# A change to a kernel

A Trainium2 kernel in raw Bass. Each change is traced through the code before it is run; then its result is given, and at the end why.

## The inputs

From the reference program:

~~~python
kernel_name = 'mk_prb_d1_jaxref_r8_747e66'
_drawn_inputs = setup_inputs
def setup_inputs(seed: int=0):
    np.random.seed(seed)
    _w = jnp.asarray
    def _L0_attn_setup():
        import jax, jax.numpy as jnp
        import numpy as np
        D_MODEL = 128
        NUM_HEADS = 16
        D_K = D_MODEL // NUM_HEADS
        BATCH, SEQ = (2, 256)
        key = jax.random.key(seed)
        k = jax.random.split(key, 5)
        std = np.sqrt(2.0 / (D_MODEL + D_MODEL)).astype(np.float32)
        return {'x': jax.random.normal(k[0], (BATCH, SEQ, D_MODEL), dtype=jnp.float32), 'WQ': jax.random.normal(k[1], (D_MODEL, D_MODEL), dtype=jnp.float32) * std, 'WK': jax.random.normal(k[2], (D_MODEL, D_MODEL), dtype=jnp.float32) * std, 'WV': jax.random.normal(k[3], (D_MODEL, D_MODEL), dtype=jnp.float32) * std, 'WO': jax.random.normal(k[4], (D_MODEL, D_MODEL), dtype=jnp.float32) * std}
    _L0_attn_in = _L0_attn_setup()
    def _L0_ffn_setup():
        import jax, jax.numpy as jnp
        import numpy as np
        FEATURES = 128
        D_IN = 128
        def fp8_gemm_optimized(x, input_scale, kernel, kernel_scale):
            s_in = input_scale[0]
            s_k = kernel_scale[0]
            x_q = (x.astype(jnp.float32) / s_in).astype(jnp.float8_e4m3fn)
            k_q = (kernel.astype(jnp.float32) / s_k).astype(jnp.float8_e4m3fn)
            y = jnp.dot(x_q.astype(jnp.float32), k_q.astype(jnp.float32), preferred_element_type=jnp.float32)
            return y * (s_in * s_k)
        key = jax.random.key(seed)
        kx, kk, kb = jax.random.split(key, 3)
        x = jax.random.normal(kx, (4, 1024, D_IN), dtype=jnp.float32)
        limit = np.sqrt(6.0 / (D_IN + FEATURES)).astype(np.float32)
        kernel = jax.random.uniform(kk, (D_IN, FEATURES), dtype=jnp.float32, minval=-limit, maxval=limit).astype(jnp.bfloat16)
        input_scale = jnp.ones((1,), dtype=jnp.float32)
        kernel_scale = jnp.ones((1,), dtype=jnp.float32)
        bias = jnp.zeros((FEATURES,), dtype=jnp.bfloat16)
        return {'x': x, 'kernel': kernel, 'input_scale': input_scale, 'kernel_scale': kernel_scale, 'bias': bias}
    _L0_ffn_in = _L0_ffn_setup()
    _d = {'L0_attn_x': _L0_attn_in['x'], 'L0_attn_WQ': _L0_attn_in['WQ'], 'L0_attn_WK': _L0_attn_in['WK'], 'L0_attn_WV': _L0_attn_in['WV'], 'L0_attn_WO': _L0_attn_in['WO'], 'L0_ffn_kernel': _L0_ffn_in['kernel'], 'L0_ffn_input_scale': _L0_ffn_in['input_scale'], 'L0_ffn_kernel_scale': _L0_ffn_in['kernel_scale'], 'L0_ffn_bias': _L0_ffn_in['bias']}
    _x0 = _d['L0_attn_x']
    _d['L0_attn_x'] = jax.random.normal(jax.random.fold_in(jax.random.key(seed), 1), (2, 1024, 128), dtype=_x0.dtype)
    del _x0
    return _d
def setup_inputs(seed=0):
    import zlib
    import numpy as np
    out = dict(_drawn_inputs(seed))
    spreads = {'L0_ffn_bias': (0.0, 0.1)}
    factors = {}
    for name, (base, spread) in spreads.items():
        noise = np.random.default_rng([zlib.crc32(name.encode()), seed]).standard_normal(out[name].shape)
        drawn = base * np.exp(spread * noise) if base else spread * noise
        out[name] = jnp.asarray(drawn.astype(out[name].dtype))
    for name, factor in factors.items():
        out[name] = (out[name] * factor).astype(out[name].dtype)
    return out
~~~

## The kernel

This version passes the check below. Parts that the changes do not touch are left out, as marked.

~~~python
import concourse.bass as bass
from concourse import mybir
from contextlib import ExitStack
fp32 = mybir.dt.float32
bf16 = mybir.dt.bfloat16
fp8 = mybir.dt.float8e4
u32 = mybir.dt.uint32
ALU = mybir.AluOpType
ACT = mybir.ActivationFunctionType
AX = mybir.AxisListType
B, S, D = 2, 1024, 128
H = 16
DK = D // H
J = 4
GB = H // J
NG = B * GB
T = S // 128
C = 512
NC = S // C
TC = C // 128
NP = 3
SPLIT_ROWS = NP * NP * DK
PAD_ROWS = 96
MAX_ROWS = PAD_ROWS + NP
VW = 32
MASKED = -3.0e38
EPS = 1e-5
SCALE = float(DK) ** -0.5
BF16_ONES = 1.0019378662109375
FP8_TOP = 240.0
OVERFLOW = 7.3e35
P_RING = 6
FX = B * S // NG
FIRST = 4
A_FIRST = 2
S_RING = 2
A_RING = 3
UNUSED = A_RING + 1
def score_steps():
    steps = []
    for c in range(NC):
        first = TC * c
        for kb in range(first + 1):
            for pair in range(2):
                steps.append((c, [(C * n, 2 * pair + n, kb, 0, C, kb == first) for n in range(2)]))
        for pair in range(2):
            steps.append((c, [p for n in range(2) for p in (
                (C * n, 2 * pair + n, first + 1, 128, 384, True),
                (C * n + 384, 2 * pair + n, first + 3, 384, 128, True))]))
        steps.append((c, [(256 * j, j, first + 2, 256, 256, True) for j in range(J)]))
    return steps
def max_units():
    units = []
    for pair in (0, 2):
        for j in (pair, pair + 1):
            units.append((0, [(0, j, 3, 0, 4, True, None)]))
        for j in (pair, pair + 1):
            units.append((0, [(0, j, 2, 0, 3, True, None), (384, j, 0, 0, 1, True, None)]))
        units.append((0, [(256 * n, pair + n, 1, 0, 2, True, None) for n in range(2)]))
    for pair in (0, 2):
        for j in (pair, pair + 1):
            for i in range(4, 8):
                units.append((1, [(0, j, i, 0, 4, False, 0)]))
            units.append((1, [(0, j, 7, 4, 4, True, 1)]))
            units.append((1, [(0, j, 6, 4, 3, True, 1), (384, j, 4, 4, 1, True, 1)]))
        units.append((1, [(256 * n, pair + n, 5, 4, 2, True, 1) for n in range(2)]))
    return units
STEPS = score_steps()
MASKED_STEPS = [n for n, (_, pieces) in enumerate(STEPS) if pieces[0][5]]
NSTEP = len(STEPS)
UNITS = max_units()
N0 = sum(c == 0 for c, _ in UNITS)
TURN = "turn"
TURN_AFTER = NP + 3
RING = UNITS[:N0 + TURN_AFTER] + [(TURN, 0)] + [*UNITS[N0 + TURN_AFTER:], (TURN, 1)]
RING_ADD = -len(RING) % A_RING
NR = len(RING) + RING_ADD
Q0_FREE = sum(c == 0 for c, _ in STEPS)
K0_FREE = Q0_FREE + 2 * TC
VALUES = {}
_s = 0
while _s < NSTEP:
    _n = 1 if _s + 1 == NSTEP or STEPS[_s + 1][0] != STEPS[_s][0] else 2
    VALUES[_s + _n - 1 + 2] = list(range(_s, _s + _n))
    _s += _n
O0_DONE = Q0_FREE - 1 + 2
def values_place(place):
    return place if place < NSTEP + 2 else place - NSTEP
def value_pieces(place):
    return sorted(((step, p) for step in VALUES.get(place, []) for p in STEPS[step][1]),
                  key=lambda e: (e[1][2], e[0], e[1][1]))
def spread_units():
    spots, at = [], 0
    for place in range(A_FIRST, NSTEP + A_FIRST):
        at += sum(piece[4] for piece in STEPS[place % NSTEP][1])
        spots.append((at, (place, 0)))
        for m, (_, piece) in enumerate(value_pieces(values_place(place))):
            at += piece[4] * PV_COST
            spots.append((at, (place, m + 1)))
    need = [TURN_COST if unit[0] == TURN else sum(128 * p[4] + 64 for p in unit[1]) for unit in RING]
    where, spent = {}, 0
    for n in range(len(RING)):
        due = at * SPAN * spent / sum(need)
        where.setdefault(min(spot for spot in spots if spot[0] >= due)[1], []).append(n)
        spent += need[n]
    return where
PV_COST = 1.25
TURN_COST = 800
SPAN = 1.0
SPREAD = spread_units()
def attention_kernel(nc, x, wq, wk, wv, wo, wf, s_in, s_k, bias, out):
    ctx = ExitStack()
    with ctx:
        def sb(name, shape, dt):
            return ctx.enter_context(nc.sbuf_tensor(name, shape, dt))
        def sem(name):
            return ctx.enter_context(nc.semaphore(name))
        parts_dram = nc.dram_tensor("parts_dram", (2, NC, NG, DK, NP, J, C), bf16, kind="Internal").ap()
        raw_dram = nc.dram_tensor("raw_dram", (NG, 128, S), fp32, kind="Internal").ap()
# ... lines 120 to 134 left out
        identf = sb("identf", [128, 128], fp32)
        ident = sb("ident", [128, 128], bf16)
        mask_qk = sb("mask_qk", [128, C], bf16)
        xnT = sb("xnT", [128, B * S], fp32)
        parts = sb("parts", [128, 2, NP, B * S], bf16)
        rest = sb("rest", [128, 2, C], fp32)
        qk1 = sb("qk1", [128, 2, S], fp32)
        v_all = sb("v_all", [128, NG, T, 32], fp32)
        xq = sb("xq", [128, B * S], bf16)
        kq = sb("kq", [128, D], bf16)
# ... lines 145 to 153 left out
        probs = sb("probs", [128, P_RING, 2 * C], fp32)
        part_min = sb("part_min", [128, J * TC, 2], fp32)
        unused = sb("unused", [128, UNUSED, 2, C], bf16)
        neg_max = sb("neg_max", [128, NC, J * TC], fp32)
        max_rest = sb("max_rest", [128, NC, J * TC], fp32)
        max_parts = sb("max_parts", [128, NC, 128], bf16)
        max_turned = sb("max_turned", [NP * J * TC, NC, 128], bf16)
        raw_sb = sb("raw_sb", [128, NC, C], fp32)
        att = sb("att", [128, NC * B, C], fp32)
# ... lines 163 to 166 left out
        ps = ctx.enter_context(nc.psum_tensor("ps", [128, 8, C], fp32))
# ... lines 168 to 178 left out
        std_ready = sem("std_ready")
        eps_set = sem("eps_set")
        xn_ready = sem("xn_ready")
        turned = sem("turned")
# ... lines 183 to 206 left out
        raw_stored = [sem(f"raw_stored{c}") for c in range(NC)]
        bank_ready = sem("bank_ready")
        bank_free = sem("bank_free")
        max_ready = sem("max_ready")
        max_chain = sem("max_chain")
        max_rows = [sem(f"max_rows{c}") for c in range(NC)]
        factors_ready = sem("factors_ready")
        quantised = sem("quantised")
# ... lines 215 to 227 left out
        NLOOP = (NG - 2) // 2
        def turned_view(bank):
            return bank[:, 0:64].bitcast(bf16)
        def store_part(eng, t, b, c, p, done):
            eng.dma_start(parts_dram[t, c, b * GB:(b + 1) * GB, :, p, :, :].rearrange("g d j t -> (g d) j t"),
                          parts[:, t, p, b * S + c * C:b * S + (c + 1) * C]).then_inc(done, 16)
        @block.sync
        def _(sp):
# ... lines 236 to 245 left out
            sp.dma_start(w_sb[:, 3, :], wo).then_inc(f_loaded, 16)
            def load_rows(G, s, c, what):
                for r in range(NP):
                    o = NP * DK * r
                    if "q" in what:
                        sp.dma_start(qr[o:o + NP * DK, s, c, :, :],
                                     parts_dram[0, c, G].rearrange("d p j t -> (d p) j t")).then_inc(rows_loaded[s][c], 16)
                    if "k" in what:
                        sp.dma_start(kr[o:o + NP * DK, s, c, :, :].rearrange("a j t -> a (j t)"),
                                     parts_dram[1, c, G, :, r].rearrange("d j t -> d (j t)").unsqueeze(1)
                                     .broadcast_to([DK, NP, J * C])).then_inc(rows_loaded[s][c], 16)
            def store_raw(G, c, done):
                sp.wait_ge(out_free, done + 1)
                sp.dma_start(raw_dram[G, :, c * C:(c + 1) * C], raw_sb[:, c, :]).then_inc(raw_stored[c], 16)
            def store_max_rows(G, s, c):
                sp.wait_ge(bank_free, A_RING + NR * G + (RING.index((TURN, 0)) + 1 if c == 0 else NR))
                sp.dma_start(qr[PAD_ROWS:PAD_ROWS + NP, s, c, :, :].rearrange("p j t -> p (j t)"),
                             max_turned[:, c, :]).then_inc(max_rows[c], 16)
            def group(G, s, loads, maxima):
                if loads:
                    sp.wait_ge(scores_ready, NSTEP * G + Q0_FREE)
                    load_rows(G + 2, s, 0, "q")
                store_raw(G, 0, NC * G + 1)
                if maxima:
                    store_max_rows(G + 1, 1 - s, 0)
                if loads:
                    sp.wait_ge(scores_ready, NSTEP * G + K0_FREE)
                    load_rows(G + 2, s, 0, "k")
                if loads:
                    sp.wait_ge(scores_ready, NSTEP * (G + 1))
                    load_rows(G + 2, s, 1, "qk")
                store_raw(G, 1, NC * G + 2)
                if maxima:
                    store_max_rows(G + 1, 1 - s, 1)
            for t in range(2):
# ... lines 281 to 290 left out
            for t in range(2):
                for p in range(NP):
                    if p < 2:
                        sp.wait_ge((qk1_ready, middle_ready)[p], (2 * (NC - 1) + t + 1, t + 1)[p])
                    else:
                        sp.wait_ge(low_ready, t + 1)
                    for c in range(NC):
# ... lines 298 to 300 left out
            with sp.Fori(0, NLOOP) as it:
                for s in range(2):
                    group(2 * it + s, s, True, True)
            group(NG - 2, 0, False, True)
            def load_att(b, c):
                src = raw_dram[b * GB:(b + 1) * GB, :, c * C:(c + 1) * C].rearrange("g (j r) t -> (g j) r t", j=J)
                n = b * NC + c
                sp.dma_start(att[:, n, :], src[:, 0:DK, :]).then_inc(att_loaded[n], 16)
                sp.dma_start(sums[:, n, :], src[:, DK:2 * DK, :]).then_inc(att_loaded[n], 16)
            for c in range(NC):
                sp.wait_ge(raw_stored[c], 16 * (GB + 1))
                load_att(0, c)
            store_raw(NG - 1, 0, NC * (NG - 1) + 1)
            sp.wait_ge(raw_stored[0], 16 * (NG + 1))
            load_att(1, 0)
            def store_out(n):
                sp.wait_ge(y_out_ready, n + 1)
                b, c = divmod(n, NC)
                sp.dma_start(out_tiles[b, :, c * TC:(c + 1) * TC, :], y_out[:, n, :, :]).then_inc(out_stored, 16)
            store_out(0)
            store_out(1)
            store_raw(NG - 1, 1, NC * NG)
            sp.wait_ge(raw_stored[1], 16 * (NG + 1))
            load_att(1, 1)
            store_out(2)
# ... lines 326 to 328 left out
        def _(pool):
# ... lines 330 to 336 left out
            pool.wait_ge(consts, 1)
            pool.tensor_copy(ident[:], identf[:]).then_inc(consts, 1)
            pool.wait_ge(consts, 3)
            pool.memset(kr[64:128].rearrange("p s c j t -> p (s c j t)").bitcast(fp32), BF16_ONES).then_inc(rows_set, 1)
# ... lines 341 to 344 left out
            def quantise(src, dst, n):
                w = src.shape[1]
                pool.tensor_scalar(f_a[:, 0:w], src, half_inverse[:, n:n + 1], FP8_TOP, ALU.mult, ALU.min)
                pool.drain()
                pool.tensor_scalar(f_a[:, 0:w], f_a[:, 0:w], -FP8_TOP, None, ALU.max)
                pool.drain()
                pool.tensor_copy(f8_big[:, 0:w], f_a[:, 0:w], saturate=False)
                pool.drain()
                pool.tensor_copy(f_c[:, 0:w], f8_big[:, 0:w])
                pool.drain()
                pool.tensor_scalar(f_b[:, 0:w], f_c[:, 0:w], -0.5, 0.5, ALU.max, ALU.min)
                pool.drain()
                pool.tensor_tensor(f_c[:, 0:w], f_c[:, 0:w], f_b[:, 0:w], ALU.subtract)
                pool.drain()
                pool.tensor_scalar(f_c[:, 0:w], f_c[:, 0:w], 2.0, None, ALU.mult)
                pool.drain()
                pool.tensor_scalar(f_a[:, 0:w], src, inverse[:, n:n + 1], 1.0, ALU.mult, ALU.min)
                pool.drain()
                pool.tensor_scalar(f_a[:, 0:w], f_a[:, 0:w], -1.0, None, ALU.max)
                pool.drain()
                pool.tensor_copy(f8_small[:, 0:w], f_a[:, 0:w], saturate=False)
# ... lines 366 to 385 left out
            def mask_probs(G, step):
# ... lines 387 to 392 left out
                else:
                    views = [blocks.rearrange("p (a b) -> p a b", a=4)[:, :, 0:128]]
                pool.wait_ge(probs_ready, NSTEP * G + step + 1)
                pool.sem_inc(mask_begun, 1)
                for view in views:
                    last = pool.affine_select(out=view, in_=view, compare_op=ALU.is_ge, fill=0.0, base=0,
                                              pattern=[[0, view.shape[1]], [1, 128]], channel_multiplier=-1)
                last.then_inc(probs_masked, 1)
            def quantise_share(n):
                pool.tensor_copy(f_x[:], xnT[:, bass.ts(n, FX)])
                pool.drain()
                return quantise(f_x[:], xq[:, bass.ts(n, FX)], 0)
            def add_bias(n):
                pool.wait_ge(ffn_scaled, n + 1)
                pool.tensor_tensor(ffn[:, n * TC:(n + 1) * TC, :], y_sb[:, n, :, :],
                                   bias_sb[:, :].unsqueeze(1).broadcast_to([128, TC, D]), ALU.add).then_inc(ffn_done, 1)
            def group(G, final_share=False, last=False):
                for step in MASKED_STEPS:
                    if step >= FIRST:
                        mask_probs(G, step)
                    if step == Q0_FREE - 1:
                        if not last:
                            done = quantise_share(G + 1)
                            if final_share:
                                done.then_inc(quantised, 1)
                        else:
                            for n in range(B * NC):
                                add_bias(n)
                if not last:
                    for step in range(FIRST):
                        mask_probs(G + 1, step)
# ... lines 424 to 433 left out
        def _(act):
            def take_std(n):
                act.wait_ge(norm, n + 1)
                act.activation(std[:, n * TC:(n + 1) * TC], moments[:, n * TC:(n + 1) * TC, 1], ACT.Sqrt,
                               bias=eps[:, 0:1]).then_inc(std_ready, 1)
            def take_xnT(n):
                act.wait_ge(turned, n + 1)
                act.activation(xnT[:, n * C:(n + 1) * C], ps[:, TURN_BANKS[n], :], ACT.Copy).then_inc(xnT_ready, 1)
            def take_qk(n):
                for t, ready in enumerate((q_ready, k_ready)):
                    bank = ps[:, PREP_BANKS[n][t], :]
                    act.wait_ge(ready, n + 1)
                    hi = act.activation(parts[:, t, 0, n * C:(n + 1) * C], bank, ACT.Copy)
                    if n < NC:
                        hi.then_inc(hi_ready, 1)
                    else:
                        act.activation(qk1[:, t, (n - NC) * C:(n - NC + 1) * C], bank, ACT.Copy).then_inc(qk1_ready, 1)
            def take_v(n):
                b, c = divmod(n, NC)
                act.wait_ge(v_ready, n + 1)
                act.activation(v_all[:, b * GB:(b + 1) * GB, c * TC:(c + 1) * TC, :],
                               ps[:, PREP_BANKS[n][2], :].rearrange("p (t g e) -> p g t e", t=TC, g=GB), ACT.Copy
                               ).then_inc(v_copied, 1)
            act.wait_ge(eps_set, 1)
            take_std(0)
            act.wait_ge(w_loaded, 48)
# ... lines 460 to 479 left out
            def exp_step(G, n, step):
                act.wait_ge(scores_ready, n + 1)
                act.wait_ge(probs_free, n + 1)
                act.activation(probs[:, step % P_RING, :], ps_scores[:, step % S_RING, :], ACT.Exp,
                               scale=SCALE).then_inc(probs_ready, 1)
            def copy_v(G, s):
                act.activation(vr[:, s, :, :, 0:DK],
                               v_all[:, G, :, :].rearrange("p t (j d) -> p t j d", j=J), ACT.Copy).then_inc(v_slot_ready, 1)
            def copy_out(G, c):
                act.wait_ge(out_ready, NC * G + c + 1)
                act.sem_inc(probs_free, 1)
                act.wait_ge(raw_stored[c], 16 * (G + 1))
                act.activation(raw_sb[:, c, :], ps_out, ACT.Copy).then_inc(out_free, 1)
            def group(G, s, last=False):
                for step in range(FIRST, NSTEP):
                    exp_step(G, NSTEP * G + step, step)
                    if step == 4 and not last:
                        act.wait_ge(probs_free, NSTEP * G + P_RING)
                        copy_v(G + 1, 1 - s)
                    if step == O0_DONE:
                        copy_out(G, 0)
                if not last:
                    for step in range(FIRST):
                        exp_step(G, NSTEP * (G + 1) + step, step)
                        if step == 1:
                            copy_out(G, 1)
# ... lines 506 to 511 left out
            act.sem_inc(raw_stored[1], 16)
            for step in range(FIRST):
                exp_step(0, step, step)
            with act.Fori(0, NLOOP) as it:
                for s in range(2):
                    group(2 * it + s, s)
            group(NG - 2, 0)
            for step in range(FIRST, 7):
                exp_step(NG - 1, NSTEP * (NG - 1) + step, step)
            copy_out(NG - 1, 0)
            for step in range(7, NSTEP):
                exp_step(NG - 1, NSTEP * (NG - 1) + step, step)
                n = step - 7
                if n < B * NC:
                    act.wait_ge(ffn_ready, n + 1)
                    act.activation(y_sb[:, n, :, :], ps_max[:, 0, :].rearrange("p (t d) -> p t d", d=D),
                                   ACT.Copy, scale=scale_both[:, 0:1]).then_inc(ffn_scaled, 1)
            copy_out(NG - 1, 1)
        @block.vector
        def _(dve):
            dve.memset(eps[:], EPS).then_inc(eps_set, 1)
            dve.memset(max_parts[:], 0.0).then_inc(eps_set, 1)
            chain = 0
            def link(ins):
                nonlocal chain
                chain += 1
                ins.then_inc(prep_chain, 1)
                dve.wait_ge(prep_chain, chain)
            def layer_norm(n):
                dve.wait_ge(x_loaded[n], 16)
                tiles = range(n * TC, (n + 1) * TC)
                for t in tiles:
                    last = dve.bn_stats(stats[:, t, :], xs[:, t, :])
                link(last)
                for t in tiles:
                    last = dve.bn_aggr(moments[:, t, :], stats[:, t, :])
                last.then_inc(norm, 1)
                dve.wait_ge(std_ready, n + 1)
                link(dve.reciprocal(rstd[:, n * TC:(n + 1) * TC], std[:, n * TC:(n + 1) * TC]))
                for t in tiles:
                    dve.tensor_scalar(xn[:, t, :], xs[:, t, :], moments[:, t, 0:1], rstd[:, t:t + 1],
                                      ALU.subtract, ALU.mult).then_inc(xn_ready, 1)
            def split(c):
                for t in range(2):
                    bank = PREP_BANKS[c][t]
                    cols = slice(c * C, (c + 1) * C)
                    done = NC * NP * c + NP * t
                    dve.wait_ge(hi_ready, 2 * c + t + 1)
                    dve.tensor_tensor(rest[:, t, :], ps[:, bank, :], parts[:, t, 0, cols], ALU.subtract).then_inc(part_ready, 1)
                    dve.wait_ge(part_ready, done + 1)
                    dve.tensor_copy(parts[:, t, 1, cols], rest[:, t, :]).then_inc(part_ready, 1)
                    dve.wait_ge(part_ready, done + 2)
                    dve.tensor_tensor(parts[:, t, 2, cols], rest[:, t, :], parts[:, t, 1, cols], ALU.subtract).then_inc(part_ready, 1)
                    dve.wait_ge(part_ready, done + 3)
            layer_norm(0)
            layer_norm(1)
            split(0)
            dve.wait_ge(f_loaded, 16 * 5)
            dve.reciprocal(inverse[:], scales[:]).then_inc(factors_ready, 1)
            dve.wait_ge(factors_ready, 1)
            dve.tensor_scalar(half_inverse[:], inverse[:], 0.5, None, ALU.mult).then_inc(factors_ready, 1)
            dve.tensor_tensor(scale_both[:], scales[:, 0:1], scales[:, 1:2], ALU.mult).then_inc(factors_ready, 1)
            split(1)
            CHAIN = NC * NP + 1
            def maxima(G, before=None):
                def split_max(c, k):
                    parts_at = [max_parts[:, c, p * J * TC:(p + 1) * J * TC] for p in range(NP)]
                    if not (c or k):
                        dve.wait_ge(eps_set, 2)
                    else:
                        dve.wait_ge(max_chain, CHAIN * G + (NP + 1) * c + k)
                    if k == 0:
                        dve.tensor_copy(parts_at[0], neg_max[:, c, :]).then_inc(max_chain, 1)
                    elif k == 1:
                        dve.tensor_tensor(max_rest[:, c, :], neg_max[:, c, :], parts_at[0], ALU.subtract).then_inc(max_chain, 1)
                    elif k == 2:
                        dve.tensor_copy(parts_at[1], max_rest[:, c, :]).then_inc(max_chain, 1)
                    else:
                        dve.tensor_tensor(parts_at[2], max_rest[:, c, :], parts_at[1], ALU.subtract).then_inc(max_ready, 1)
                for n, unit in enumerate(RING):
                    if before:
                        before(n)
                    dve.wait_ge(bank_ready, NR * G + n + 1)
                    if unit[0] != TURN and unit[1][0][5]:
                        dve.sem_inc(max_begun, 1)
                    bank = ps_max[:, n % A_RING, :]
                    if unit[0] == TURN:
                        c = unit[1]
                        if not (isinstance(G, int) and G == 0):
                            dve.wait_ge(max_rows[c], 16 * G)
                        dve.tensor_copy(max_turned[:, c, :], turned_view(bank)[0:NP * J * TC]).then_inc(
                            bank_free, 1 + (RING_ADD if n == len(RING) - 1 else 0))
                        continue
                    for k, (col, j, i, _, blocks, diag, part) in enumerate(unit[1]):
                        src = bank[:, col:col + 128 * blocks]
                        at = j * TC + i % TC
                        to = neg_max[:, 0, at:at + 1] if part is None else part_min[:, at, part:part + 1]
                        if diag:
                            last = dve.tensor_tensor_reduce(
                                out=unused[:, n % UNUSED, k, 0:128 * blocks], in0=src,
                                in1=mask_qk[:, C - 128 * blocks:], scale=-1.0, scalar=-MASKED, op0=ALU.add,
                                op1=ALU.min, accum_out=to)
                        else:
                            last = dve.tensor_reduce(to, src, AX.X, ALU.max, negate=True)
                    last.then_inc(bank_free, 1)
                    if N0 < n <= N0 + NP + 1:
                        if n == N0 + 1:
                            dve.wait_ge(bank_free, NR * G + N0 + A_RING)
                        split_max(0, n - N0 - 1)
                    if n == len(RING) - 2:
                        dve.wait_ge(bank_free, NR * G + n + 1 + A_RING)
                        dve.tensor_reduce(neg_max[:, 1, :], part_min[:], AX.X, ALU.min).then_inc(max_chain, 1)
                        for k in range(NP + 1):
                            split_max(1, k)
            dve.sem_inc(bank_free, A_RING)
            maxima(0, lambda n: n in LATE_NORMS and layer_norm(NC + LATE_NORMS.index(n)))
            with dve.Fori(0, NLOOP) as it:
                for s in range(2):
                    maxima(2 * it + s + 1)
            maxima(NG - 1)
            fin = 0
            def fin_link(ins):
                nonlocal fin
                fin += 1
                ins.then_inc(fin_chain, 1)
                dve.wait_ge(fin_chain, fin)
            def finish_att(n):
                dve.wait_ge(att_loaded[n], 32)
                fin_link(dve.reciprocal(sums[:, n, :], sums[:, n, :]))
                dve.tensor_tensor(att[:, n, :], att[:, n, :], sums[:, n, :], ALU.mult).then_inc(att_ready, 1)
            def finish_out(n):
                dve.wait_ge(y_ready, n + 1)
                tiles = slice(n * TC, (n + 1) * TC)
                ins = dve.tensor_tensor(y_out[:, n, :, :], ps_max[:, 1 + n % 2, :].rearrange("p (t d) -> p t d", d=D),
                                        xs[:, tiles, :], ALU.add)
                ins.then_inc(y_used, 1)
                dve.wait_ge(y_used, n + 1)
                dve.wait_ge(ffn_done, n + 1)
                dve.tensor_tensor(y_out[:, n, :, :], y_out[:, n, :, :], ffn[:, tiles, :], ALU.add).then_inc(y_out_ready, 1)
# ... lines 651 to 659 left out
        def _(pe):
            pe.wait_ge(consts, 1)
            pe.wait_ge(w_loaded, 48)
            def turn_x(n):
                for i in range(TC):
                    pe.wait_ge(xn_ready, n * TC + i + 1)
                    last = pe.transpose(ps[:, TURN_BANKS[n], i * 128:(i + 1) * 128], xn[:, n * TC + i, :], identf[:])
                last.then_inc(turned, 1)
            def project_in(n):
                bq, bk, bv = PREP_BANKS[n]
                pe.wait_ge(xnT_ready, n + 1)
                moving = xnT[:, n * C:(n + 1) * C]
                pe.matmul(ps[:, bq, :], w_qk[:, 0, :], moving, start=True, stop=True).then_inc(q_ready, 1)
                pe.matmul(ps[:, bk, :], w_qk[:, 1, :], moving, start=True, stop=True).then_inc(k_ready, 1)
                if n >= NC:
                    pe.wait_ge(v_copied, n)
                for i in range(TC):
                    last = pe.matmul(ps[:, bv, i * 128:(i + 1) * 128], xnT[:, (n * TC + i) * 128:(n * TC + i + 1) * 128],
                                     w_sb[:, 2, :], start=True, stop=True)
                last.then_inc(v_ready, 1)
            turn_x(0)
            pe.wait_ge(w_turned, 2)
            project_in(0)
            turn_x(1)
            project_in(1)
            def ring_unit(G, s, n):
                unit = RING[n]
                bank = ps_max[:, n % A_RING, :]
                if unit[0] == TURN:
                    c = unit[1]
                    pe.wait_ge(max_ready, NC * G + c + 1)
                    pe.wait_ge(bank_free, NR * G + n + 1)
                    pe.transpose(turned_view(bank), max_parts[:, c, :], ident[:]).then_inc(
                        bank_ready, 1 + (RING_ADD if n == len(RING) - 1 else 0))
                    return
                c, pieces = unit
                pe.wait_ge(bank_free, NR * G + n + 1)
                for col, j, i, k0, nk, _, _ in pieces:
                    width = nk * 128
                    q0 = (i % TC) * 128
                    last = pe.matmul(bank[:, col:col + width], qr[0:PAD_ROWS, s, i // TC, j, q0:q0 + 128],
                                     kr[0:PAD_ROWS, s, k0 // TC, j, (k0 % TC) * 128:(k0 % TC) * 128 + width],
                                     start=True, stop=True)
                last.then_inc(bank_ready, 1)
            def pass_a(G, s, turn, ns):
                for n in ns:
                    if n == 0:
                        pe.wait_ge(rows_loaded[s][0], 16 * 2 * NP * (turn + 1))
                    if n == N0:
                        pe.wait_ge(rows_loaded[s][1], 16 * 2 * NP * (turn + 1))
                    ring_unit(G, s, n)
            def scores(G, s, n, step):
                c, pieces = STEPS[step]
                if step == 0 or step == Q0_FREE:
                    pe.wait_ge(max_rows[c], 16 * (G + 1))
                if not (isinstance(n, int) and n < S_RING):
                    pe.wait_ge(probs_ready, n + 1 - S_RING)
                for col, j, kb, q0, width, _ in pieces:
                    to = ps_scores[:, step % S_RING, :]
                    last = pe.matmul(to[:, col:col + width],
                                     kr[0:MAX_ROWS, s, kb // TC, j, (kb % TC) * 128:(kb % TC) * 128 + 128],
                                     qr[0:MAX_ROWS, s, c, j, q0:q0 + width], start=True, stop=True)
                last.then_inc(scores_ready, 1)
            def values(G, s, place, between):
                steps = VALUES.get(place)
                if steps is None:
                    between(0)
                    return
                c = STEPS[steps[0]][0]
                between(0)
                if steps[0] == 0:
                    pe.wait_ge(v_slot_ready, G + 1)
                if steps[0] in (0, Q0_FREE):
                    pe.wait_ge(out_free, NC * G + c + 1)
                if steps[-1] in MASKED_STEPS:
                    pe.wait_ge(probs_masked, len(MASKED_STEPS) * G + MASKED_STEPS.index(steps[-1]) + 1)
                else:
                    pe.wait_ge(probs_ready, NSTEP * G + steps[-1] + 1)
                todo = value_pieces(place)
                for m, (step, (col, j, kb, q0, width, _)) in enumerate(todo):
                    ins = pe.matmul(ps_out[32 * j:32 * j + 32, q0:q0 + width], vr[:, s, kb, j, :],
                                    probs[:, step % P_RING, col:col + width], start=(kb == 0), stop=(kb == TC * c + 2),
                                    skip_group_check=True)
                    if m == len(todo) - 1:
                        if steps[-1] in (Q0_FREE - 1, NSTEP - 1):
                            ins.then_inc(out_ready, 1)
                        else:
                            ins.then_inc(probs_free, len(steps))
                    between(m + 1)
            def group(G, s, turn, following=True, after_next=True, extra=None):
                for place in range(FIRST, NSTEP + FIRST):
                    if place < NSTEP:
                        scores(G, s, NSTEP * G + place, place)
                    elif following:
                        scores(G + 1, 1 - s, NSTEP * (G + 1) + place - NSTEP, place - NSTEP)
                    elif place >= NSTEP + 2:
                        break
                    def between(m):
                        if place < NSTEP + A_FIRST:
                            if following:
                                pass_a(G + 1, 1 - s, turn + s, SPREAD.get((place, m), []))
                        elif after_next:
                            pass_a(G + 2, s, turn + 1, SPREAD.get((place - NSTEP, m), []))
                    if place < NSTEP + 2:
                        values(G, s, place, between)
                    else:
                        values(G + 1, 1 - s, place - NSTEP, between)
                    if extra:
                        extra(place)
            pe.wait_ge(v_copied, 1)
            pe.wait_ge(part_ready, 2 * NP)
            turn_x(2)
            pass_a(0, 0, 0, range(A_PARTS[0]))
            turn_x(3)
            pe.wait_ge(v_copied, NC)
            pe.wait_ge(part_ready, 2 * NC * NP)
            project_in(2)
            pass_a(0, 0, 0, range(A_PARTS[0], A_PARTS[1]))
            pe.wait_ge(xnT_ready, B * NC)
            project_in(3)
            pass_a(0, 0, 0, range(A_PARTS[1], AHEAD))
            pe.wait_ge(v_copied, B * NC)
            for place in range(FIRST):
                scores(0, 0, place, place)
                if place < A_FIRST:
                    begin, end = (AHEAD + (len(RING) - AHEAD) * n // A_FIRST for n in (place, place + 1))
                    pass_a(0, 0, 0, range(begin, end))
                values(0, 0, place, lambda m: place >= A_FIRST and pass_a(1, 1, 0, SPREAD.get((place, m), [])))
            with pe.Fori(0, NLOOP) as it:
                for s in range(2):
                    group(2 * it + s, s, it)
            group(NG - 2, 0, NG // 2 - 1, after_next=False)
            def dense(n):
                if n == 0:
                    pe.wait_ge(bank_free, NR * NG + A_RING)
                    pe.wait_ge(quantised, 1)
                else:
                    pe.wait_ge(ffn_scaled, n)
                for i in range(TC):
                    t = n * TC + i
                    last = pe.matmul(ps_max[:, 0, i * 128:(i + 1) * 128], xq[:, t * 128:(t + 1) * 128], kq[:],
                                     start=True, stop=True)
                last.then_inc(ffn_ready, 1)
            def project(n):
                pe.wait_ge(att_ready, n + 1)
                if n >= 2:
                    pe.wait_ge(y_used, n - 1)
                if n == 0:
                    pe.wait_ge(f_loaded, 16 * 5)
                for i in range(TC):
                    last = pe.matmul(ps_max[:, 1 + n % 2, i * 128:(i + 1) * 128], att[:, n, i * 128:(i + 1) * 128],
                                     w_sb[:, 3, :], start=True, stop=True)
                last.then_inc(y_ready, 1)
            def last_group_extra(place):
                if 7 <= place < 7 + B * NC:
                    dense(place - 7)
                if place == 11:
                    project(0)
                if place == 13:
                    project(1)
            group(NG - 1, 1, NG // 2 - 1, following=False, after_next=False, extra=last_group_extra)
            project(2)
            project(3)
LATE_NORMS = [0, 3]
A_PARTS = [4, 8]
AHEAD = 20
PREP_BANKS = [(4, 5, 6), (7, 0, 1), (0, 1, 2), (3, 7, 2)]
TURN_BANKS = [0, 1, 2, 3]
_INS = ['L0_attn_x', 'L0_attn_WQ', 'L0_attn_WK', 'L0_attn_WV', 'L0_attn_WO', 'L0_ffn_kernel',
        'L0_ffn_input_scale', 'L0_ffn_kernel_scale', 'L0_ffn_bias']
def kernel(**inputs):
# ... lines 831 to 836 left out
    for name in _INS:
        a = _np.ascontiguousarray(inputs[name])
        arrays[f"in_{name}"] = a
        args.append(nc.dram_tensor(f"in_{name}", a.shape, _mybir.dt.from_np(a.dtype), kind="ExternalInput").ap())
    out = nc.dram_tensor("out", (B, S, D), fp32, kind="ExternalOutput").ap()
    attention_kernel(nc, *args, out)
    r = _run(nc, [arrays], core_ids=[0])
    return r.results[0]["out"]
~~~

## The check

Each version is built for the chip and then run in the instruction-level simulator with its race detector on. The run must end, and the outputs must be finite and agree with the reference within bounds. A version can fail by a data race, a semaphore race, a deadlock, NaN or inf, wrong values, a read of memory that it has not written, or a refusal by the build. The simulator fills memory that was never written with NaN and refuses most reads of bytes that still belong to an earlier tile.

## Change 1, to the kernel above

~~~diff
--- before.py
+++ after.py
@@ -32,7 +32,7 @@
 P_RING = 6
 FX = B * S // NG
 FIRST = 4
-A_FIRST = 2
+A_FIRST = 1
 S_RING = 2
 A_RING = 3
 UNUSED = A_RING + 1
@@ -71,8 +71,9 @@
 UNITS = max_units()
 N0 = sum(c == 0 for c, _ in UNITS)
 TURN = "turn"
-TURN_AFTER = NP + 3
-RING = UNITS[:N0 + TURN_AFTER] + [(TURN, 0)] + [*UNITS[N0 + TURN_AFTER:], (TURN, 1)]
+RING = UNITS[:4] + [(TURN, 1)] + UNITS[4:N0 + NP + 3] + [(TURN, 0)] + UNITS[N0 + NP + 3:]
+TURN_AT = [RING.index((TURN, c)) for c in range(NC)]
+C0_LAST, C1_FIRST = RING.index(UNITS[N0 - 1]), RING.index(UNITS[N0])
 RING_ADD = -len(RING) % A_RING
 NR = len(RING) + RING_ADD
 Q0_FREE = sum(c == 0 for c, _ in STEPS)
@@ -258,7 +259,7 @@
                 sp.wait_ge(out_free, done + 1)
                 sp.dma_start(raw_dram[G, :, c * C:(c + 1) * C], raw_sb[:, c, :]).then_inc(raw_stored[c], 16)
             def store_max_rows(G, s, c):
-                sp.wait_ge(bank_free, A_RING + NR * G + (RING.index((TURN, 0)) + 1 if c == 0 else NR))
+                sp.wait_ge(bank_free, A_RING + NR * (G + c) + TURN_AT[c] + 1)
                 sp.dma_start(qr[PAD_ROWS:PAD_ROWS + NP, s, c, :, :].rearrange("p j t -> p (j t)"),
                              max_turned[:, c, :]).then_inc(max_rows[c], 16)
             def group(G, s, loads, maxima):
@@ -574,12 +575,11 @@
             split(1)
             CHAIN = NC * NP + 1
             def maxima(G, before=None):
+                first = isinstance(G, int) and G == 0
                 def split_max(c, k):
                     parts_at = [max_parts[:, c, p * J * TC:(p + 1) * J * TC] for p in range(NP)]
-                    if not (c or k):
-                        dve.wait_ge(eps_set, 2)
-                    else:
-                        dve.wait_ge(max_chain, CHAIN * G + (NP + 1) * c + k)
+                    if c == 1 or k > 0:
+                        dve.wait_ge(max_chain, CHAIN * G + k - NP * c)
                     if k == 0:
                         dve.tensor_copy(parts_at[0], neg_max[:, c, :]).then_inc(max_chain, 1)
                     elif k == 1:
@@ -588,19 +588,42 @@
                         dve.tensor_copy(parts_at[1], max_rest[:, c, :]).then_inc(max_chain, 1)
                     else:
                         dve.tensor_tensor(parts_at[2], max_rest[:, c, :], parts_at[1], ALU.subtract).then_inc(max_ready, 1)
+                def split_last(n):
+                    if n == 0:
+                        dve.wait_ge(bank_free, NR * G + A_RING)
+                        dve.tensor_reduce(neg_max[:, 1, :], part_min[:], AX.X, ALU.min).then_inc(max_chain, 1)
+                    elif n <= 2:
+                        split_max(1, 2 * n - 2)
+                        split_max(1, 2 * n - 1)
                 for n, unit in enumerate(RING):
                     if before:
                         before(n)
+                    if not first:
+                        split_last(n)
+                    if C0_LAST + 2 <= n <= C0_LAST + NP + 2:
+                        if n == C0_LAST + 2:
+                            dve.wait_ge(bank_free, NR * G + C0_LAST + 1 + A_RING)
+                        split_max(0, n - C0_LAST - 2)
+                    if first and n == TURN_AT[1]:
+                        continue
+                    if isinstance(G, int) and G == NG and n < TURN_AT[1]:
+                        continue
+                    count = 1 + (RING_ADD if n == len(RING) - 1 else 0)
+                    if first and n == TURN_AT[1] - 1:
+                        count += 1
+                    if isinstance(G, int) and G == NG:
+                        count += n
                     dve.wait_ge(bank_ready, NR * G + n + 1)
                     if unit[0] != TURN and unit[1][0][5]:
                         dve.sem_inc(max_begun, 1)
                     bank = ps_max[:, n % A_RING, :]
                     if unit[0] == TURN:
                         c = unit[1]
-                        if not (isinstance(G, int) and G == 0):
-                            dve.wait_ge(max_rows[c], 16 * G)
-                        dve.tensor_copy(max_turned[:, c, :], turned_view(bank)[0:NP * J * TC]).then_inc(
-                            bank_free, 1 + (RING_ADD if n == len(RING) - 1 else 0))
+                        if not (isinstance(G, int) and G <= c):
+                            dve.wait_ge(max_rows[c], 16 * (G - c))
+                        dve.tensor_copy(max_turned[:, c, :], turned_view(bank)[0:NP * J * TC]).then_inc(bank_free, count)
+                        if isinstance(G, int) and G == NG:
+                            return
                         continue
                     for k, (col, j, i, _, blocks, diag, part) in enumerate(unit[1]):
                         src = bank[:, col:col + 128 * blocks]
@@ -613,22 +636,15 @@
                                 op1=ALU.min, accum_out=to)
                         else:
                             last = dve.tensor_reduce(to, src, AX.X, ALU.max, negate=True)
-                    last.then_inc(bank_free, 1)
-                    if N0 < n <= N0 + NP + 1:
-                        if n == N0 + 1:
-                            dve.wait_ge(bank_free, NR * G + N0 + A_RING)
-                        split_max(0, n - N0 - 1)
-                    if n == len(RING) - 2:
-                        dve.wait_ge(bank_free, NR * G + n + 1 + A_RING)
-                        dve.tensor_reduce(neg_max[:, 1, :], part_min[:], AX.X, ALU.min).then_inc(max_chain, 1)
-                        for k in range(NP + 1):
-                            split_max(1, k)
+                    last.then_inc(bank_free, count)
             dve.sem_inc(bank_free, A_RING)
+            dve.wait_ge(eps_set, 2)
             maxima(0, lambda n: n in LATE_NORMS and layer_norm(NC + LATE_NORMS.index(n)))
             with dve.Fori(0, NLOOP) as it:
                 for s in range(2):
                     maxima(2 * it + s + 1)
             maxima(NG - 1)
+            maxima(NG)
             fin = 0
             def fin_link(ins):
                 nonlocal fin
@@ -685,12 +701,18 @@
             def ring_unit(G, s, n):
                 unit = RING[n]
                 bank = ps_max[:, n % A_RING, :]
+                if n == TURN_AT[1] and isinstance(G, int) and G == 0:
+                    return
+                count = 1 + (RING_ADD if n == len(RING) - 1 else 0)
+                if isinstance(G, int) and G == 0 and n == TURN_AT[1] - 1:
+                    count += 1
+                if isinstance(G, int) and G == NG:
+                    count += n
                 if unit[0] == TURN:
                     c = unit[1]
-                    pe.wait_ge(max_ready, NC * G + c + 1)
+                    pe.wait_ge(max_ready, NC * (G - c) + c + 1)
                     pe.wait_ge(bank_free, NR * G + n + 1)
-                    pe.transpose(turned_view(bank), max_parts[:, c, :], ident[:]).then_inc(
-                        bank_ready, 1 + (RING_ADD if n == len(RING) - 1 else 0))
+                    pe.transpose(turned_view(bank), max_parts[:, c, :], ident[:]).then_inc(bank_ready, count)
                     return
                 c, pieces = unit
                 pe.wait_ge(bank_free, NR * G + n + 1)
@@ -700,12 +722,12 @@
                     last = pe.matmul(bank[:, col:col + width], qr[0:PAD_ROWS, s, i // TC, j, q0:q0 + 128],
                                      kr[0:PAD_ROWS, s, k0 // TC, j, (k0 % TC) * 128:(k0 % TC) * 128 + width],
                                      start=True, stop=True)
-                last.then_inc(bank_ready, 1)
+                last.then_inc(bank_ready, count)
             def pass_a(G, s, turn, ns):
                 for n in ns:
                     if n == 0:
                         pe.wait_ge(rows_loaded[s][0], 16 * 2 * NP * (turn + 1))
-                    if n == N0:
+                    if n == C1_FIRST:
                         pe.wait_ge(rows_loaded[s][1], 16 * 2 * NP * (turn + 1))
                     ring_unit(G, s, n)
             def scores(G, s, n, step):
@@ -760,6 +782,8 @@
                                 pass_a(G + 1, 1 - s, turn + s, SPREAD.get((place, m), []))
                         elif after_next:
                             pass_a(G + 2, s, turn + 1, SPREAD.get((place - NSTEP, m), []))
+                        elif following and TURN_AT[1] in SPREAD.get((place - NSTEP, m), []):
+                            ring_unit(NG, s, TURN_AT[1])
                     if place < NSTEP + 2:
                         values(G, s, place, between)
                     else:
@@ -779,19 +803,20 @@
             project_in(3)
             pass_a(0, 0, 0, range(A_PARTS[1], AHEAD))
             pe.wait_ge(v_copied, B * NC)
+            rest = [(0, n) for n in range(AHEAD, len(RING))] + [
+                (1, n) for n in sorted(n for (place, _), ns in SPREAD.items() if place < FIRST for n in ns)]
             for place in range(FIRST):
                 scores(0, 0, place, place)
-                if place < A_FIRST:
-                    begin, end = (AHEAD + (len(RING) - AHEAD) * n // A_FIRST for n in (place, place + 1))
-                    pass_a(0, 0, 0, range(begin, end))
-                values(0, 0, place, lambda m: place >= A_FIRST and pass_a(1, 1, 0, SPREAD.get((place, m), [])))
+                for G, n in rest[len(rest) * place // FIRST:len(rest) * (place + 1) // FIRST]:
+                    pass_a(G, G, 0, [n])
+                values(0, 0, place, lambda m: None)
             with pe.Fori(0, NLOOP) as it:
                 for s in range(2):
                     group(2 * it + s, s, it)
             group(NG - 2, 0, NG // 2 - 1, after_next=False)
             def dense(n):
                 if n == 0:
-                    pe.wait_ge(bank_free, NR * NG + A_RING)
+                    pe.wait_ge(bank_free, NR * NG + A_RING + TURN_AT[1] + 1)
                     pe.wait_ge(quantised, 1)
                 else:
                     pe.wait_ge(ffn_scaled, n)
~~~

### Trace

1. The diff, hunk by hunk.
 - `A_FIRST` goes from 2 to 1, which moves the places in `SPREAD`.
 - `RING` is reordered: `(TURN, 1)` now sits after four units and handles the previous group. `TURN_AT`, `C0_LAST` and `C1_FIRST` are new.
 - `store_max_rows` has a new `bank_free` threshold.
 - DVE `split_max`: new `max_chain` waits, and the `eps_set` wait moves out.
 - DVE `split_last` is new and works on `part_min`, `neg_max[:, 1]` and `max_parts[:, 1]`. Skips and `count` are added for G = 0 and G = NG, along with new `max_rows` waits.
 - The old split placement is removed, and `maxima(NG)` is added.
 - PE `ring_unit`: skip, `count`, and a new `max_ready` threshold.
 - `pass_a` waits for chunk 1 at `C1_FIRST`.
 - `group` gains a call `ring_unit(NG, s, TURN_AT[1])`.
 - The prologue uses a list `rest`; `dense` waits for a higher `bank_free`.

2. Constants. Chunk 0 gives 5 units per pair, so N0 = 10. Chunk 1 gives 13 per pair, 26 in all, so there are 36 units. `RING` is 4 + 1 + 12 + 1 + 20 = 38 long. `TURN_AT` = [17, 4], `C0_LAST` = 10, `C1_FIRST` = 11. `RING_ADD` = -38 % 3 = 1, so NR = 39. NG = 2·4 = 8, NLOOP = 3 and CHAIN = 7. NSTEP = 5 + 13 = 18, Q0_FREE = 5.

3. Does the `max_chain` arithmetic hold with chunk 1 one group late? Iteration 0 makes 3 increments (chunk 0, k = 0 to 2). Iteration G ≥ 1 first makes the reduce's increment, from 7G-4 to 7G-3, and then chunk 1's three. `split_max(1, k)` waits for `CHAIN * G + k - NP * c` = 7G + k - 3: 7G-3 at k = 0 (the reduce is done) and 7G at k = 3 (`parts_at[1]` is written). Chunk 0 then waits for 7G+1, 7G+2 and 7G+3, one per preceding increment. The counts agree.

4. Are the sources of the splits complete? For chunk 0, n = 12 waits for `NR * G + C0_LAST + 1 + A_RING` = 39G + 14, which is the frees through n = 10. For chunk 1, n = 0 waits for 39G + 3, which is everything in the previous group, so `part_min` is whole. The next write to `part_min` is at n = 11, and the `max_chain` waits at n = 1 have already covered the reduce's read. `max_parts` is overwritten only after DVE has seen `bank_ready` of the preceding transpose of the same chunk. The moved `eps_set` wait still precedes the first split. Ordering closes here.

5. Do `max_ready` thresholds match? The order is chunk 0 of group 0 (1), chunk 1 of group 0 (2, in iteration 1), chunk 0 of group 1 (3). PE waits for `NC * (G - c) + c + 1`: 2G+1 for chunk 0 and 2G for chunk 1. At the tail, 2·8 = 16 is reached by `split_last(2)` inside `maxima(NG)`, which needs only `bank_free` ≥ 312 + 3 = 315.

6. G = 0 skips ring entry 4. On both sides entry 3 gets `count` = 2, so `bank_ready` after entry 3 is 5 and `bank_free` is 3 + 5 = 8. That is what entry 4 would have left. Entry 5 uses bank 2 and PE waits for 6, which means entry 2 is freed. After group 0 `bank_free` is 3 + 39 = 42. The skip balances because the compensation comes from an entry that does run, before the gap.

7. A middle trip, G = 3. PE's wait for entry n is `NR * G + n + 1`. At n = 4 that is 117 + 5 = 122. DVE has 3 + 117 = 120 from earlier groups, and entries 0 and 1 of this group bring 122. The wait means "two entries of this group are freed", and those entries exist.

8. The tail, G = NG = 8. Is the call reached? Need before entry 4 is 576 + 576 + 640 + 640 = 2432 of 23104. The spread's total `at` is 18·1024 plus 1.25 times the 17 steps valued in places 1 to 18, which is 18432 + 21760 = 40192. Entry 4 is due at about 4231. Spots: places 1 and 2 end at 1024 and 2048; place 3 begins at 3072 and its value pieces add 640 each, giving 3712 and 4352. So entry 4 lies at (3, 2). In `group(NG - 2, ..., after_next=False)`, `place` = 21 takes `elif following and TURN_AT[1] in ...` at m = 2, and PE calls `ring_unit(8, s, 4)`. All of group 7's ring has been issued at places below 19.

9. Can PE pass its waits there? `pe.wait_ge(max_ready, ...)` asks for 16, which step 5 provides. Then `pe.wait_ge(bank_free, NR * G + n + 1)` asks for 312 + 5 = 317. The supply is `dve.sem_inc(bank_free, A_RING)` = 3 plus 39 for each of groups 0 to 7, so 315. Entries 0 to 3 of group 8 are not run: DVE takes `continue` for `n < TURN_AT[1]` without an increment. Their four counts are folded into entry 4's own increment, `count += n`, which gives 5.

10. Could that increment arrive first? DVE at n = 4 of `maxima(NG)` executes `dve.wait_ge(bank_ready, NR * G + n + 1)`, also 317. PE has raised `bank_ready` to 312, and the missing 5 hang on the transpose that waits for `bank_free` ≥ 317. So PE waits for DVE at 317 against 315, and DVE waits for PE at 317 against 312. Unlike step 6, the compensation comes after the gap. No other printed line increments `bank_free`: the remaining increments are on ring entries, and DVE's left-out tail comes after the blocked wait in the same stream. The Trainium skill says engines run their own streams and meet only through semaphores, so nothing else releases the pair.

11. Remaining places. `store_max_rows(7, 1, 1)` waits for 3 + 312 + 5 = 320 and `dense(0)` for 312 + 3 + 5 = 320. Both equal the total after the final transpose, so they are consistent with each other but unreachable. DVE's `max_rows` wait at the tail is 16·7 and does not depend on the blocked store. In steady state the store of chunk 1 for G+1 needs entry 4 of G+2, whose chunk-0 rows are loaded earlier in the same SP `group`, so no cycle arises there. The SP prologue that stores group 0's rows is partly left out and is not judged.

12. Weighing. The per-group arithmetic and the reuse of `neg_max`, `part_min`, `max_parts` and the three banks hold. The final lone transpose is certain to stick: its slot wait is two higher than the semaphore can reach, on every schedule. No earlier race or bad read appears in the printed lines. The forecast is a hang of PE and DVE in group 6's trailing places, with SP and the later work behind them.

Verdict before the run: it deadlocks (chance of passing: 3 in 100).

### Result

The version deadlocked.

~~~text
DeadlockException: Deadlock detected!
simulate(): machine quiescent with 5 timeline(s) still parked — deadlock:
  Core 0: DVE waits for PE, PE waits for DVE.
  The program has branches, so an instruction said to be still to come may never run.
  Core 0: DVE is stuck at I-1999 (EventSemaphore, just before kernel.py:624): bank_ready (Sem145) is 312 and must be >= 317. PE I-3191 (Matmult, kernel.py:715) would add 5, but comes 1 instruction after I-3190, where PE is stuck.
  Core 0: PE is stuck at I-3190 (EventSemaphore, just before kernel.py:715): bank_free (Sem146) is 315 and must be >= 317. DVE I-2000 (TensorCopy, kernel.py:624) would add 5, but comes 1 instruction after I-1999, where DVE is stuck.
  Core 0: ACT is stuck at I-1123 (EventSemaphore, just before kernel.py:484): scores_ready (Sem135) is 130 and must be >= 131. PE I-3198 (Matmult, kernel.py:741) would add 1, but comes 7 instructions after I-3190, where PE is stuck; 13 more instructions would add to it.
  Core 0: PL is stuck at I-711 (EventSemaphore, just before kernel.py:399): probs_ready (Sem136) is 130 and must be >= 131. ACT I-1124 (Activation, kernel.py:484) would add 1, but comes 1 instruction after I-1123, where ACT is stuck; 13 more instructions would add to it.
  Core 0: SP is stuck at I-314 (DMACopy, kernel.py:263): bank_free (Sem146) is 315 and must be >= 320. DVE I-2000 (TensorCopy, kernel.py:624) would add 5, but comes 1 instruction after I-1999, where DVE is stuck.
~~~

## Trying a fix

Steps 9 and 10 found this: PE is stuck at `bank_free` 315 of 317, DVE at `bank_ready` 312 of 317. The tail's slot wait has to ask for 315, which means all of group 7 is freed; the compensating `count` already gives 317 and 320.

~~~diff
--- before.py
+++ after.py
@@ -712,5 +712,6 @@
                     c = unit[1]
                     pe.wait_ge(max_ready, NC * (G - c) + c + 1)
-                    pe.wait_ge(bank_free, NR * G + n + 1)
+                    tail = isinstance(G, int) and G == NG
+                    pe.wait_ge(bank_free, NR * G + (A_RING if tail else n + 1))
                     pe.transpose(turned_view(bank), max_parts[:, c, :], ident[:]).then_inc(bank_ready, count)
                     return
~~~

DVE reaches 315 without the tail transpose, so PE issues it and `bank_ready` becomes 317. DVE copies and raises `bank_free` to 320, which the chunk 1 store and `dense(0)` await. At 315 every earlier reader of bank 1 has finished, so the lower threshold opens no overwrite. The main risk is a fault after group 6 that the deadlock hid, or one in left-out lines; the printed tail counts agree. Chance of passing: 90 in 100.

The patched version passed the check.

The run confirms that the tail transpose completes and the later waits are met in the simulator; the patched version was not run on a chip. The patch cures the fault and adds no order beyond what is needed: entry 37 of group 7 is the last user of bank 1, and its free brings `bank_free` to 315. It gives up no part of the change.

## Why change 1 failed

The deciding rule is the code's own semaphore arithmetic: a wait must be reachable from increments that do not themselves depend on it. In `count += n` for G = NG, the skipped entries' counts come only after the wait that asks for them. Before the change `(TURN, 1)` ended its own group's ring, behind entries that all ran, so no lone tail entry existed.

A chip would likely hang too: the Trainium skill's page "Debugging Trainium Hangs" lists an unsatisfiable set of semaphore waits as a cause. Not run on a chip.

The trace in hindsight. The forecast was right, by the right cause. Steps 9 and 10 decided it, and step 8's figures recount: total 40192, entry 4 due at about 4231, spot (3, 2).

The failing run settles that the tail call is reached and that SP's store waits for 320, as step 11 computed; `dense(0)`'s wait for 320 was not reached there. The patched version, which changes only the slot wait of the turn, passes that wait too. Its pass also bears out, in the simulator only, the balance in steps 3 to 7 and the SP prologue that step 11 left unjudged.

To carry over. When a ring's final partial turn skips entries and folds their counts into a later entry, check that no wait which must pass before the later entry's increment, its own slot wait included, already requires the counts that the increment is about to supply.
